# A change to a kernel

A Trainium2 kernel in raw Bass. Each change is traced through the code before it is run; then its result is given, and at the end why.

## The inputs

From the reference program:

~~~python
kernel_name = 'mk_metaformer_d2_conv_nhwc512_r4_d81c88'
~~~

The reference program's inputs, by name, type and shape:

~~~text
x: float32 [4, 32, 32, 128]
L0_conv_qkv_w: float32 [384, 128]
L0_conv_qkv_b: float32 [384]
L0_conv_proj_w: float32 [128, 128]
L0_conv_proj_b: float32 [128]
L0_ffn_router_w: float32 [128, 8]
L0_ffn_w1: float32 [8, 128, 256]
L0_ffn_w2: float32 [8, 256, 128]
L0_ffn_w3: float32 [8, 128, 256]
L1_conv_gamma: float32 [1, 1, 1, 128]
L1_conv_beta: float32 [1, 1, 1, 128]
L1_ffn_router_w: float32 [128, 8]
L1_ffn_router_b: float32 [8]
L1_ffn_w1: float32 [8, 128, 256]
L1_ffn_b1: float32 [8, 256]
L1_ffn_wg: float32 [8, 256, 256]
L1_ffn_bg: float32 [8, 256]
L1_ffn_wv: float32 [8, 256, 256]
L1_ffn_bv: float32 [8, 256]
L1_ffn_w2: float32 [8, 256, 128]
L1_ffn_b2: float32 [8, 128]
~~~

## The kernel

This version passes the check below. Parts that the changes do not touch are left out, as marked.

~~~python
import numpy as np
import concourse.bass as bass
from concourse import mybir
from contextlib import ExitStack
F32 = mybir.dt.float32
F32R = mybir.dt.float32r
BF16 = mybir.dt.bfloat16
I32, U32, U16 = mybir.dt.int32, mybir.dt.uint32, mybir.dt.uint16
ALU = mybir.AluOpType
ACT = mybir.ActivationFunctionType
AXIS_X = mybir.AxisListType.X
P = 128
TOKENS = 4 * 32 * 32
TILES = TOKENS // P
BLOCK = 512
BLOCKS = TOKENS // BLOCK
BT = BLOCK // P
WIN = 64
BW = BLOCK // WIN
HEADS, HD = 16, 8
HP = HEADS // 2
E, FF = 8, 256
FT = FF // P
UNITS = E * FT
GROUPS, MEMBERS = 4, 32
ATT_EPS, TOK_EPS, WHITEN_EPS = 1e-6, 1e-5, 1e-7
NEWTON_STEPS = 3
def constants():
# ... lines 29 to 33 left out
    n = np.arange(WIN)
    place = np.where(d[:, None] < half, n[None, :] // 8, n[None, :] % 8)
    ang = place * inv[:, None]
    cos, sin = np.cos(ang), np.sin(ang) * np.where(d % 2, 1.0, -1.0)[:, None]
    scale = HD ** -0.5
    e = np.arange(E)
    return {
        "ident": np.eye(P),
        "rope": np.concatenate([cos * scale, sin * scale, cos, sin], 1),
        "in_quad": (head[:, None] % 4 == np.arange(4)[None, :]),
        "block_mean": np.full((P, P), 1.0 / BLOCK),
        "same_group": (ch[:, None] // MEMBERS == ch[None, :] // MEMBERS),
        "minus_half": np.full((P, BT), -0.5),
        "first_wins": np.broadcast_to(E - e[None, :], (P, E)),
        "region": np.broadcast_to(REGION * e[None, :], (P, E)),
        "region_end": REGION * e[None, :] + ch[:, None],
        "up_to": np.broadcast_to((e[None, :] <= e[:, None]).reshape(1, E * E), (P, E * E)),
        "slot_no": np.broadcast_to(np.repeat(np.arange(GROUP_MAX), E + 1)[None, :], (P, GROUP_MAX * (E + 1))),
    }
def half_constants():
    one = np.uint16(0x3F80)
    return np.concatenate([np.eye(P), np.triu(np.ones((P, P)), 1), np.ones((P, P))], 1).astype(np.uint16) * one
REGION = TOKENS + P
REGION_ROWS = E * REGION + P
PAIRS = 2 * TOKENS
ROW, GATE_AT, PLACE_AT = 130, 128, 129
OUT_OF_RANGE = 1 << 20
FILL = 16
FILLS = -(-REGION_ROWS // (P * FILL))
UNIT = 8
MOE_GROUPS = (8, 16, 16, 31)
GROUP_AT = tuple(sum(MOE_GROUPS[:g]) for g in range(len(MOE_GROUPS)))
GROUP_MAX = max(MOE_GROUPS)
TILES_MOE = sum(MOE_GROUPS)
REGS = 8
RING = 16
YRING = 4
FLIGHTS = 8
CONST_AT, CONST_WIDTH = {}, 0
for _name, _table in constants().items():
    CONST_AT[_name] = (CONST_WIDTH, _table.shape[1])
    CONST_WIDTH += _table.shape[1]
SMALL_AT, SMALL_WIDTH = {}, 0
for _name, _width in (("qk_bias", 4), ("v_bias", P), ("proj_bias", P), ("router0", E), ("router1", E),
                      ("router1_bias", E), ("gamma", P), ("beta", P), ("b1", UNITS)):
    SMALL_AT[_name] = (SMALL_WIDTH, _width)
    SMALL_WIDTH += _width
PIECES = BLOCKS * BT
BLOCK_STEP = {"a_stats": -8, "a_y": -7, "T": -6, "Q": -5, "Q_turn": -4, "K": -4, "K_turn": -3, "Q0": -3, "Kb0": -2,
              "Q1": -1, "Kb1": -1, "V0": 0, "Vm0": 1, "V1": 2, "Vm1": 3, "J": 7, "J_add": 7, "stats1": 7, "rows": 8, "turn": 9}
UNIT_STEP = {"logits": 10, "route": 11, "gates": 11, "place": 12, "list": 13}
PIECE_STEP = {"S": -1, "max": 0, "sub": 0, "exp": 0, "sum": 1, "norm": 1, "PT": 2, "O": 3}
PUT_STEP = 12
SPLIT_STEP = tuple(3 * e - 6 for e in range(E))
TILE0 = PIECES + 1
FOLD_AT, FOLD_GAP = TILE0 + 22, 5
RAW_AT = 31
WARM_PIECE, WARM_BLOCK, WARM_CHAIN = 8, 6, 3
COV_STEP = {"sum0": 0, "c_stats": 0, "yc": 1, "yturn": 2, "mean": 2, "cov": 3}
HEAD1 = {0: 0, 1: 1, 2: 2, 3: 3, 4: 8, 5: 10, 6: 16, 7: 18}
ROUTE1 = (3, 5, 16, 24)
PUT1 = {0: tuple([4] * 8), 1: tuple(8 + j for j in range(8)), 2: tuple(19 + j for j in range(8)), 3: tuple(27 + 2 * j for j in range(8))}
TILE1 = 8
ORDER = ("up", "Vm0", "Vm1", "O", "S", "J", "V0", "V1", "dn", "out", "xt", "ht",
         "a_y", "Kb0", "Kb1", "rows", "route", "white", "max", "sub", "J_add", "stats1", "a_stats", "Q_turn", "K_turn", "sum", "exp",
         "Q0", "Q1", "norm", "yc", "sum0", "T", "turn", "logits", "gates", "place", "list", "put",
         "PT", "Q", "K", "split", "fold_w", "fold", "c_stats", "yturn", "mean", "cov")
def tile_steps(layer, at):
    for t in range(TILES_MOE):
        T = layer * TILES_MOE + t
        if t % 2 == 0:
            yield at[t] - 1, "xt", layer * PAIRS_MOE + t // 2
        yield at[t], "up", T
        yield at[t] + 1, "ht", T
        yield at[t] + 2, "dn", T
        yield at[t] + 2, "out", T
def first_layer():
    for n in range(BLOCKS):
        for name, s in BLOCK_STEP.items():
            yield BT * n + s, name, n
    for p in range(PIECES):
        for name, s in PIECE_STEP.items():
            yield p + s, name, p
    for u in range(len(MOE_GROUPS)):
        last = BT * (2 * u + 1)
        for name, s in UNIT_STEP.items():
            yield last + s, name, 2 * u + 1 if name == "logits" else u
        for j in range(UNIT):
            yield last + PUT_STEP + (2 * j if u == 3 else j), "put", u * UNIT + j
    for e in range(E):
        yield SPLIT_STEP[e], "split", e
        yield FOLD_AT + FOLD_GAP * e - 2, "fold_w", e
        yield FOLD_AT + FOLD_GAP * e, "fold", e
    yield from tile_steps(0, [TILE0 + t for t in range(TILES_MOE)])
def between():
    for i in range(BLOCKS):
        for name, s in COV_STEP.items():
            yield i + s, name, i
def second_layer():
    for i in range(BLOCKS):
        b, s, gap = BLOCKS + i, HEAD1[i], 1 if i >= 4 else 0
        yield s, "white", i
        yield s + gap + 0.1, "stats1", b
        yield s + 2 * gap + 0.2, "rows", b
        yield s + 1 + 3 * gap, "turn", b
        if b % 2:
            yield s + 1 + 4 * gap, "logits", b
    for u in range(len(MOE_GROUPS)):
        U, s = len(MOE_GROUPS) + u, ROUTE1[u]
        yield s, "route", U
        yield s, "gates", U
        yield s + (u > 0), "place", U
        yield s + (u > 0), "list", U
        for j in range(UNIT):
            yield PUT1[u][j], "put", U * UNIT + j
    yield from tile_steps(1, [TILE1 + t for t in range(TILES_MOE)])
def in_order(steps):
    return [(name, i) for _, _, i, name in sorted((s, ORDER.index(name), i, name) for s, name, i in steps)]
PAIRS_MOE = (TILES_MOE + 1) // 2
LAYER0, MIDDLE, LAYER1 = in_order(first_layer()), in_order(between()), in_order(second_layer())
PAIRED = {"S": (0, 4), "PT": (6,), "Q": (6,), "K": (6,)}
COV_BANKS, UP_BANKS, WHITE_BANKS = (4, 5, 6, 7), (0, 7), (6, 4)
BANK = {"T": 2, "V0": 3, "V1": 3, "turn": 3, "O": 2, "J": 3, "logits": 2, "place": 2, "xt": 1, "ht": 5, "dn": 4, "fold": 6}
TURNS = {**PAIRED, "up": UP_BANKS, "white": WHITE_BANKS, "yturn": COV_BANKS, "mean": COV_BANKS, "cov": COV_BANKS}
SIDE, NEWTON0, NEWTON1 = 3, 6, 7
def bank_fills():
    table, needs, filled, turn, pair_end, single_end = {}, {}, [0] * 8, {}, [0] * 8, [0] * 8
    for name, i in LAYER0 + MIDDLE + LAYER1:
        if name in TURNS:
            banks = TURNS[name]
            b = banks[turn.get(banks, 0) % len(banks)]
            turn[banks] = turn.get(banks, 0) + 1
        elif name in BANK:
            b = BANK[name]
        else:
            continue
        needs[name, i] = [(b, filled[b])] if filled[b] else []
        table[name, i] = (b, filled[b])
        filled[b] += 1
        if name in PAIRED:
            pair_end[b + 1] = filled[b]
            if single_end[b + 1]:
                needs[name, i].append((b + 1, single_end[b + 1]))
                single_end[b + 1] = 0
        elif b % 2:
            single_end[b] = filled[b]
            if pair_end[b]:
                needs[name, i].append((b - 1, pair_end[b]))
                pair_end[b] = 0
    return table, needs
FILL_OF, NEEDS = bank_fills()
def build(nc, x, const, halves, small, att_w, proj_w, w13, w2_0, w1gv, w2_1, gv_bias, b2, place, out):
    ctx = ExitStack()
    with ctx:
        def sb(name, shape, dt=F32):
            return ctx.enter_context(nc.sbuf_tensor(name, shape, dt))
        def sem(name):
            return ctx.enter_context(nc.semaphore(name))
        def after(engine, semaphore, count):
            if count > 0:
                engine.wait_ge(semaphore, count)
        X = sb("X", [P, TILES, P])
        C = sb("C", [P, CONST_WIDTH])
        S = sb("S", [P, SMALL_WIDTH])
        qkv_w = sb("qkv_w", [P, 5, P])
        wo = sb("wo", [P, P])
        half = sb("half", [P, 3 * P], U16)
        before_b = half[:, P:2 * P].bitcast(BF16)
        ones_b = half[:, 2 * P:3 * P].bitcast(BF16)
        att_bias = sb("att_bias", [P, P])
# ... lines 204 to 218 left out
        RAW = FT * (P + 2 * FF)
# ... lines 220 to 238 left out
        where_f = sb("where_f", [P, UNIT, 2])
        where = sb("where", [P, 2, 2 * UNIT], U32)
        ends = sb("ends", [P, E], U32)
        count = sb("count", [P, 2, 2, E])
# ... lines 243 to 250 left out
        row_f, exp_f = sb("row_f", [1, GROUP_MAX]), sb("exp_f", [1, GROUP_MAX])
        todo = sb("todo", [1, 2 * len(MOE_GROUPS), 2, 32], I32)
        with ExitStack() as attention:
            def asb(name, shape):
                return attention.enter_context(nc.sbuf_tensor(name, shape, F32))
            ya = asb("ya", [P, BT, P])
            yaT = [work[:, k, :] for k in (4, 5)]
            Q = asb("Q", [P, BLOCK])
# ... lines 259 to 263 left out
            PT = asb("PT", [P, HP, P])
# ... lines 265 to 273 left out
        def features(i):
            return Wh[0][:, i, :].bitcast(F32)
        def on(n):
            return On if n % 2 else spare[:, 0:BLOCK]
        def sx(p):
            k = p % BT
            return Sx[:, k, :] if k < 3 else spare[:, UNIT * ROW:UNIT * ROW + HEADS * WIN]
        def con(name):
            a, w = CONST_AT[name]
            return C[:, a:a + w]
        def par(name):
            a, w = SMALL_AT[name]
            return S[:, a:a + w]
        ident = con("ident")
        bank = ctx.enter_context(nc.psum_tensor("bank", [P, 8, 512], F32))
# ... lines 289 to 310 left out
        region_set = [sem(f"region_set{l}") for l in range(2)]
        sorted_in = [sem(f"sorted_in{u}") for u in range(2 * len(MOE_GROUPS))]
        row_in = [sem(f"row_in{k}") for k in range(FLIGHTS)]
        y_out = [sem(f"y_out{k}") for k in range(FLIGHTS)]
# ... lines 315 to 317 left out
        TRACE_STEP, FIRST_STEP = 10, 13
        region = [nc.dram_tensor(f"region{l}", (REGION_ROWS, ROW), F32).ap() for l in range(2)]
        results = [nc.dram_tensor(f"results{l}", (PAIRS, P), F32).ap() for l in range(2)]
        by_token = [r.rearrange("(p t k) d -> p t (k d)", p=P, k=2) for r in results]
        def xb(i):
            return X[:, i * BT:(i + 1) * BT, :]
        def over_tiles(row):
            return row.unsqueeze(1).to_broadcast([P, BT, P])
        def unit_rows(U):
            if U < len(MOE_GROUPS):
                return (rows_a, rowbuf[:, :, :].rearrange("p (j k) n -> p j k n", k=2), rows_a, rows_c)[U]
            return rows_b if U % 2 else rows_a
        def rows_reused(engine, U):
            last = {2: 0, 4: 2, 6: 4, 7: 5}.get(U)
            if last is not None:
                engine.wait_ge(sorted_in[last], sorted_count(last))
        def sorted_count(U):
            return 16 * (2 * UNIT + (E if U == len(MOE_GROUPS) - 1 else 0))
        block = ctx.enter_context(nc.Block())
        def wait_full(engine, name, i):
            b, k = FILL_OF[name, i]
            engine.wait_ge(bank_full[b], k + 1)
            return b
        def wait_freed(engine, name, i):
            b, k = FILL_OF[name, i]
            engine.wait_ge(bank_free[b], k + 1)
        def free(name, i):
            return bank_free[FILL_OF[name, i][0]]
        def layer_of(T):
            return T // TILES_MOE
        def wait_rows(engine, T):
            k = T % FLIGHTS
            per = [16 * (1 + layer_of(t)) for t in range(k, T + 1, FLIGHTS)]
            engine.wait_ge(row_in[k], sum(per))
        def wait_written(engine, T):
            engine.wait_ge(y_out[T % FLIGHTS], 16 * (T // FLIGHTS + 1))
        def tile_values(engine, T, what, top):
            layer, t = layer_of(T), T % TILES_MOE
            g = max(k for k, at in enumerate(GROUP_AT) if at <= t)
            first = t - GROUP_AT[g]
            _, values = nc.values_load_multi_w_load_instructions(
                todo[0:1, layer * len(MOE_GROUPS) + g, what, first:first + REGS], engines=(engine,), min_val=0,
                max_val=top, skip_runtime_bounds_check_because="the list is clamped where it is made")
            return values
        raw_at = [RAW_AT + FOLD_GAP * e for e in range(E)]
        def sp_tiles(sp, layer):
            for t in range(TILES_MOE):
                T, k = layer * TILES_MOE + t, (layer * TILES_MOE + t) % RING
                if t in GROUP_AT:
                    U = layer * len(MOE_GROUPS) + GROUP_AT.index(t)
                    if T == 0:
                        sp.wait_ge(sorted_in[1], sorted_count(1))
                    if t == 0:
                        sp.wait_ge(region_set[layer], 16 * (FILLS if layer else 1))
                    sp.wait_ge(sorted_in[U], sorted_count(U))
                    sp.wait_ge(todo_sb, U + 1)
                if t % REGS == 0:
                    starts = tile_values(mybir.EngineType.SP, T, 0, E * REGION)
                    experts = tile_values(mybir.EngineType.SP, T, 1, E - 1) if layer else None
                if T >= RING:
                    wait_written(sp, T - RING)
                if T >= FLIGHTS:
                    wait_rows(sp, T - FLIGHTS)
                if not layer and t in raw_at:
                    e = raw_at.index(t)
                    if e == 0:
                        sp.wait_ge(sorted_in[3], sorted_count(3))
                        sp.dma_start(gv_row, gv_bias).then_inc(ld_gv, 16)
                    else:
                        wait_full(sp, "fold", e - 1)
                    sp.dma_start(raw1, w1gv[e]).then_inc(ld_raw1, 16)
                sp.dma_start(rowbuf[:, k, :], region[layer][bass.ds(starts[t % REGS], P), :])\
                    .then_inc(row_in[T % FLIGHTS], 16)
                if layer:
                    sp.dma_start(b2buf[:, k, :], b2[bass.ds(experts[t % REGS], 1), :].to_broadcast([P, P]))\
                        .then_inc(row_in[T % FLIGHTS], 16)
            for T in range((layer + 1) * TILES_MOE - FLIGHTS, (layer + 1) * TILES_MOE):
                wait_written(sp, T)
        def sp_fetch(sp, layer):
            for i in range(BLOCKS):
                f = layer * BLOCKS + i
                after(sp, x_sum, 2 * (f - 3))
                sp.dma_start(fetched[:, f % 4, :, :], by_token[layer][:, i * BT:(i + 1) * BT, :])\
                    .then_inc(fetched_in[f % 4], 16)
        @block.sync
        def _(sp):
# ... lines 404 to 416 left out
            sp.wait_ge(pad_sb, 2)
            sp.dma_start(region[0][E * REGION:, :], pad[:, :]).then_inc(region_set[0], 16)
            for f in range(FILLS):
                n = min(FILL, REGION_ROWS // P - f * FILL)
                rows_f = region[1][f * P * FILL:f * P * FILL + P * n, :]
                sp.dma_start(rows_f.rearrange("(p r) n -> p r n", p=P), pad[:, :].unsqueeze(1).to_broadcast([P, n, ROW]))\
                    .then_inc(region_set[1], 16)
# ... lines 424 to 426 left out
            sp_fetch(sp, 1)
            for i in range(BLOCKS):
                sp.wait_ge(x_sum, 2 * (BLOCKS + i + 1))
                sp.dma_start(out[:, i * BT:(i + 1) * BT, :], xb(i)).then_inc(stored, 16)
            sp.wait_ge(stored, 16 * BLOCKS)
        def pool_power(s, i):
            pool = nc.gpsimd
            pool.wait_ge(var_sb[s], i + 1)
            after(pool, y_sb[s], BT * (i - 1))
            pool.tensor_tensor(rstd[s][:, i % 2, :], var[s][:, i % 2, :], con("minus_half"), ALU.pow).then_inc(rstd_sb[s], 1)
        def pool_step(name, i):
            pool = nc.gpsimd
            if name == "a_stats":
                pool_power("a", i)
            if name == "split":
                pool.wait_ge(w0h, i + 1)
                pool.tensor_tensor(Wl[0][:, i, :], raw0[:, i % 2, :], Wh[0][:, i, :].bitcast(F32), ALU.subtract)\
                    .then_inc(w0l, 1)
            if name == "T":
                if i == 0:
                    pool.wait_ge(abias_sb, 1)
                pool.wait_ge(y_sb["a"], BT * (i + 1))
                pool.tensor_tensor(xb(i), xb(i), over_tiles(att_bias[:, :]), ALU.add).then_inc(x_bias, 1)
            if name in ("Q0", "Q1"):
                h = int(name[1])
                at = slice(h * BLOCK // 2, (h + 1) * BLOCK // 2)
                wait_freed(pool, "Q", i)
                if i > 0:
                    wait_full(pool, "S", BT * i - 3 + 2 * h)
                pool.tensor_tensor(Q[:, at], tq[:, 0, at], tq[:, 1, at], ALU.add).then_inc(q_m, 1)
            if name == "K_turn":
                wait_freed(pool, "K", i)
                pool.tensor_tensor(kr, tk[:, 0, :], tk[:, 1, :], ALU.add).then_inc(k_r, 1)
            if name == "norm":
                pool.wait_ge(p_rec, i + 1)
                p = sx(i).rearrange("p (h m) -> p h m", h=HEADS)
                pool.tensor_tensor(p, p, srec[:, i % BT, :].unsqueeze(2).to_broadcast([P, HEADS, WIN]), ALU.mult)\
                    .then_inc(p_nrm, 1)
            if name == "stats1":
                pool_power("m", i)
            if name == "white":
                if i == 0:
                    pool.wait_ge(brow_sb, 1)
                pool.wait_ge(y_sb["c"], BT * (i + 1))
                pool.tensor_tensor(xb(i), xb(i), over_tiles(brow[:, :]), ALU.add).then_inc(x_beta, 1)
            if name == "c_stats":
                pool_power("c", i)
            if name == "route":
                if i == 0:
                    pool.wait_ge(ld_place, 16)
                rows_reused(pool, i)
                u = i % len(MOE_GROUPS)
                mine = place_c[:, u * 2 * UNIT:(u + 1) * 2 * UNIT].rearrange("p (t k) -> p t k", k=2)
                pool.tensor_copy(unit_rows(i)[:, :, :, PLACE_AT].bitcast(U32), mine).then_inc(place_sb, 1)
            if name == "put":
                pool_put(i // UNIT, i % UNIT)
            if name == "out":
                T, layer = i, layer_of(i)
                wait_freed(pool, "dn", T)
                if T >= FLIGHTS:
                    wait_written(pool, T - FLIGHTS)
                at = rowbuf[:, T % RING, PLACE_AT:PLACE_AT + 1].bitcast(U32)
                pool.indirect_dma_start(results[layer], bass.IndirectOffsetOnAxis(ap=at, axis=0), ysb[:, T % YRING, :],
                                        None, bounds_check=PAIRS - 1, oob_is_err=False).then_inc(y_out[T % FLIGHTS], 16)
        def pool_put(U, j):
            pool, layer = nc.gpsimd, U // len(MOE_GROUPS)
            if j == 0:
                pool.wait_ge(twin_sb, 2 * U + 2)
                pool.wait_ge(place_sb, U + 1)
                pool.wait_ge(gates_sb, 2 * U + 2)
                pool.wait_ge(where_sb, U + 1)
                if layer:
                    pool.wait_ge(region_set[1], 16 * FILLS)
            for k in range(2):
                at = where[:, U % 2, 2 * j + k:2 * j + k + 1]
                pool.indirect_dma_start(region[layer], bass.IndirectOffsetOnAxis(ap=at, axis=0),
                                        unit_rows(U)[:, j, k, :], None, bounds_check=REGION_ROWS - 1, oob_is_err=False)\
                    .then_inc(sorted_in[U], 16)
            if U == len(MOE_GROUPS) - 1 and j == UNIT - 1:
                pool.wait_ge(ends_sb, 1)
                for e in range(E):
                    pool.indirect_dma_start(region[0], bass.IndirectOffsetOnAxis(ap=ends[:, e:e + 1], axis=0),
                                            pad[:, :], None, bounds_check=REGION_ROWS - 1, oob_is_err=False)\
                        .then_inc(sorted_in[U], 16)
        @block.gpsimd
        def _(pool):
            pool.memset(Vm[:, :, :, :], 0.0).then_inc(setup, 1)
            pool.memset(pad[:, :], 0.0).then_inc(pad_sb, 1)
            pool.wait_ge(pad_sb, 1)
            pool.memset(pad[:, PLACE_AT:PLACE_AT + 1].bitcast(U32), OUT_OF_RANGE).then_inc(pad_sb, 1)
            pool.memset(cov_acc[:, :], 0.0).then_inc(means_set, 1)
            pool.memset(means[:, :], 0.0).then_inc(means_set, 1)
            for l in range(2):
                pool.memset(count[:, l, 0, :], 0.0).then_inc(tables_sb, 1)
                pool.memset(done_t[:, l, 0, :], 0.0).then_inc(tables_sb, 1)
            pool.memset(cum0[:, :], 0.0).then_inc(tables_sb, 1)
            pool.memset(passed[:, :, :], 0.0).then_inc(tables_sb, 1)
            pool.memset(base9[:, :], float(E * REGION)).then_inc(tables_sb, 1)
            pool.memset(todo[:, :, :, :], 0).then_inc(tables_sb, 1)
            pool.memset(member[:, UNIT, :], 0.0).then_inc(tables_sb, 1)
            pool.wait_ge(ld_const, 32)
            for name, i in LAYER0:
                pool_step(name, i)
            for name, i in MIDDLE:
                pool_step(name, i)
            pool.wait_ge(newton, TRACE_STEP)
            pool.tensor_tensor(rstrace[:, :], trace[:, :], con("minus_half")[:, 0:1], ALU.pow).then_inc(wh_ready, 1)
            for name, i in LAYER1:
                pool_step(name, i)
        def pair_width(q):
            first = 2 * (q % PAIRS_MOE)
            return P * (min(TILES_MOE, first + 2) - first)
        def act_step(name, i):
            act = nc.scalar
            if name == "split":
                act.wait_ge(w13_slot[i % 2], 16 * (i // 2 + 1))
                act.activation(Wh[0][:, i, :], raw0[:, i % 2, :], ACT.Copy).then_inc(w0h, 1)
            if name == "fold":
                b = wait_full(act, "fold", i)
                act.activation(Wh[1][:, i, :], bank[:, b, :], ACT.Copy).then_inc(w1h, 1)
            if name == "a_y":
                act.wait_ge(nmr_sb["a"], i + 1)
                if i > 0:
                    wait_full(act, "T", i - 1)
                for k in range(BT):
                    act.activation(ya[:, k, :], X[:, i * BT + k, :], ACT.Identity, bias=nmr["a"][:, i % 2, k:k + 1],
                                   scale=rstd["a"][:, i % 2, k:k + 1]).then_inc(y_sb["a"], 1)
            if name == "T":
                b = wait_full(act, "T", i)
                act.activation(yaT[i % 2], bank[:, b, :], ACT.Copy).then_inc(free("T", i), 1)
            if name in ("Vm0", "Vm1"):
                v = "V" + name[2]
                b, h = wait_full(act, v, i), BW // 2
                half_w = slice(int(name[2]) * h, int(name[2]) * h + h)
                for j in range(4):
                    act.activation(Vm[:, half_w, j, :].rearrange("p w (q j c) -> p w q j c", q=2, j=4)[:, :, :, j, :],
                                   bank[:, b, 0:h * WIN].rearrange("p (w q j c) -> p w q j c", w=h, q=2, j=4)[:, :, :, j, :],
                                   ACT.Copy).then_inc(free(v, i) if j == 3 else v_sb, 1)
            if name in ("Kb0", "Kb1"):
                h = int(name[2])
# ... lines 567 to 583 left out
            if name == "rows":
                u, rows = i // 2, unit_rows(i // 2)
                act.wait_ge(nmr_sb["m"], i + 1)
                if i % 2 == 0:
                    rows_reused(act, u)
                at = BT * (i % 2)
                for k in range(BT):
                    act.activation(rows[:, at + k, 0, 0:P], X[:, (i % BLOCKS) * BT + k, :], ACT.Identity,
                                   bias=nmr["m"][:, i % 2, k:k + 1], scale=rstd["m"][:, i % 2, k:k + 1]).then_inc(y_sb["m"], 1)
                act.wait_ge(y_sb["m"], BT * (i + 1))
                act.activation(rows[:, at:at + BT, 1, 0:P], rows[:, at:at + BT, 0, 0:P], ACT.Copy).then_inc(twin_sb, 1)
            if name == "turn":
                b = wait_full(act, "turn", i)
# ... lines 597 to 600 left out
            if name == "xt":
                w, bias = pair_width(i), float(i // PAIRS_MOE)
                b = wait_full(act, "xt", i)
                if bias:
                    act.activation(xh[:, i % 2, 0:w], bank[:, b, 0:w], ACT.Identity, bias=bias).then_inc(xh_sb, 1)
                else:
                    act.activation(xh[:, i % 2, 0:w], bank[:, b, 0:w], ACT.Copy).then_inc(xh_sb, 1)
            if name == "up":
# ... lines 609 to 612 left out
            if name == "ht":
# ... lines 614 to 616 left out
                act.activation(hT[:, i % 2, :], bank[:, b, 0:FF], ACT.Copy).then_inc(free("ht", i), 1)
            if name == "dn" and layer_of(i) == 0:
                b = wait_full(act, "dn", i)
                if i >= YRING:
# ... lines 621 to 633 left out
        def _(act):
            act.dma_start(qkv_w[:, :, :], att_w).then_inc(ld_att, 16)
            act.dma_start(S[:, :], small).then_inc(ld_small, 16)
            act.dma_start(wo[:, :], proj_w).then_inc(ld_att, 16)
            act.wait_ge(ld_const, 32)
            act.wait_ge(setup, 1)
            for name, i in LAYER0:
                act_step(name, i)
            for name, i in MIDDLE:
                act_step(name, i)
            for name, i in LAYER1:
                act_step(name, i)
        routed = [0]
        def mark(ins):
            ins.then_inc(route, 1)
            routed[0] += 1
            return routed[0]
        def hold(count_):
            nc.vector.wait_ge(route, count_)
        def over_experts(row):
            return row.unsqueeze(2).to_broadcast([P, UNIT, E])
        def pick_first(values, best, first, k):
            v = nc.vector
            hold(mark(v.tensor_reduce(best[:, :], values[:, :, :], AXIS_X, ALU.max)))
            hold(mark(v.tensor_tensor(won[:, :, :], values[:, :, :], over_experts(best[:, :]), ALU.is_equal)))
            hold(mark(v.tensor_tensor(won[:, :, :], won[:, :, :],
                                      con("first_wins").unsqueeze(1).to_broadcast([P, UNIT, E]), ALU.mult)))
            hold(mark(v.tensor_reduce(first[:, :], won[:, :, :], AXIS_X, ALU.max)))
            hold(mark(v.tensor_tensor(chosen[:, :, k, :], won[:, :, :], over_experts(first[:, :]), ALU.is_equal)))
        def dve_norm(s, i, block_, eps_):
            dve, v = nc.vector, nc.vector
            for k in range(BT):
                v.bn_stats(stats[s][:, k, :], X[:, block_ * BT + k, :]).then_inc(st[s], 1)
            for k in range(BT):
                dve.wait_ge(st[s], i * BT + k + 1)
                v.bn_aggr(mv[s][:, i % 2, k, :], stats[s][:, k, :]).then_inc(mv_sb[s], 1)
            dve.wait_ge(mv_sb[s], BT * (i + 1))
            after(dve, rstd_sb[s], i - 1)
            v.tensor_scalar(var[s][:, i % 2, :], mv[s][:, i % 2, :, 1], eps_, None, ALU.add).then_inc(var_sb[s], 1)
        def dve_shift(s, i):
            dve = nc.vector
            dve.wait_ge(rstd_sb[s], i + 1)
            nc.vector.scalar_tensor_tensor(out=nmr[s][:, i % 2, :], in0=mv[s][:, i % 2, :, 0], scalar=-1.0, in1=rstd[s][:, i % 2, :],
                                           op0=ALU.mult, op1=ALU.mult).then_inc(nmr_sb[s], 1)
        def rotate(name, i, dst, col, done):
            b, dve = wait_full(nc.vector, name, i), nc.vector
            for h in range(2):
                table = con("rope")[:, (col + h) * WIN:(col + h + 1) * WIN].unsqueeze(1).to_broadcast([P, BW, WIN])
                nc.vector.scalar_tensor_tensor(
                    out=dst[:, h, :].rearrange("p (w m) -> p w m", w=BW),
                    in0=bank[:, b + h, :].rearrange("p (w m) -> p w m", w=BW),
                    scalar=par("qk_bias")[:, col + h:col + h + 1], in1=table, op0=ALU.add, op1=ALU.mult)\
                    .then_inc(free(name, i) if h else done, 1)
        def dve_step(name, i):
            dve, v = nc.vector, nc.vector
# ... lines 689 to 741 left out
            if name == "stats1":
                wait_freed(dve, "white" if i >= BLOCKS else "J", i % BLOCKS)
                dve_norm("m", i, i % BLOCKS, TOK_EPS)
            if name == "rows":
# ... lines 746 to 752 left out
            if name == "xt":
# ... lines 754 to 756 left out
                if bias:
                    v.scalar_tensor_tensor(out=xl[:, i % 2, 0:w], in0=bank[:, b, 0:w], scalar=float(bias), in1=high,
                                           op0=ALU.add, op1=ALU.subtract).then_inc(free("xt", i), 1)
                else:
                    v.tensor_tensor(xl[:, i % 2, 0:w], bank[:, b, 0:w], high, ALU.subtract).then_inc(free("xt", i), 1)
            if name == "up":
# ... lines 763 to 766 left out
                v.scalar_tensor_tensor(out=hh[:, i % 2, :], in0=sg[:, i % 2, :],
                                       scalar=rowbuf[:, i % RING, GATE_AT:GATE_AT + 1], in1=bank[:, b, FF:2 * FF],
                                       op0=ALU.mult, op1=ALU.mult).then_inc(free("up", i), 1)
            if name == "dn" and layer_of(i) == 1:
                b = wait_full(dve, "dn", i)
                wait_rows(dve, i)
# ... lines 773 to 783 left out
            if name == "mean":
                b = wait_full(dve, "mean", i)
                if i == 0:
                    dve.wait_ge(means_set, 2)
                else:
                    dve.wait_ge(mean_row, i)
                v.scalar_tensor_tensor(out=means[:, :], in0=bank[:, b, 0:P], scalar=ident[:, i:i + 1], in1=means[:, :],
# ... lines 791 to 798 left out
        def dve_sum(f):
            dve, i = nc.vector, f % BLOCKS
            dve.wait_ge(fetched_in[f % 4], 16 * (f // 4 + 1))
            for k in range(2):
                if k:
                    dve.wait_ge(x_sum, 2 * f + 1)
                nc.vector.tensor_tensor(xb(i), xb(i), fetched[:, f % 4, :, k * P:(k + 1) * P], ALU.add).then_inc(x_sum, 1)
        def dve_fold(e):
            dve, v = nc.vector, nc.vector
            if e == 0:
                dve.wait_ge(ld_small, 16)
                v.tensor_scalar(b1_share[:, :], par("b1"), 1.0 / P, None, ALU.mult).then_inc(share_sb, 1)
                dve.wait_ge(ld_gv, 16)
                v.tensor_scalar(gv_row, gv_row, 1.0 / P, None, ALU.mult).then_inc(share_sb, 1)
                dve.wait_ge(share_sb, 1)
            dve.wait_ge(ld_raw1, 16 * (e + 1))
# ... lines 815 to 820 left out
            for t in range(FT):
                v.tensor_scalar(w1[:, t, :], w1[:, t, :], w1_mean[:, 1, t:t + 1], None, ALU.add).then_inc(w1_ready, 1)
        def dve_route(U):
            dve, v = nc.vector, nc.vector
            layer, u = U // len(MOE_GROUPS), U % len(MOE_GROUPS)
            b = wait_full(dve, "logits", 2 * U + 1)
            logits = bank[:, b, 0:UNIT * E].rearrange("p (t e) -> p t e", t=UNIT)
            if U == 0:
                dve.wait_ge(tables_sb, 9)
            if layer:
                v.tensor_tensor(lg1[:, :, :], logits, par("router1_bias").unsqueeze(1).to_broadcast([P, UNIT, E]),
                                ALU.add).then_inc(free("logits", 2 * U + 1), 1)
            else:
                v.tensor_copy(lg1[:, :, :], logits).then_inc(free("logits", 2 * U + 1), 1)
            wait_freed(dve, "logits", 2 * U + 1)
# ... lines 836 to 842 left out
            v.tensor_tensor(expo[:, :, E], top2[:, :], top1[:, :], ALU.subtract).then_inc(diff_sb, 1)
            hold(mark(v.tensor_tensor(base_e[:, :], count[:, layer, u % 2, :], con("region"), ALU.add)))
        def dve_place(U):
            dve, v = nc.vector, nc.vector
            layer, u = U // len(MOE_GROUPS), U % len(MOE_GROUPS)
            b = wait_full(dve, "place", U)
            table = bank[:, b, 0:(UNIT + 1) * E].rearrange("p (t e) -> p t e", e=E)
# ... lines 850 to 853 left out
            wait_freed(dve, "place", U)
            if U == len(MOE_GROUPS) - 1:
                hold(mark(v.tensor_tensor(base_e[:, :], count[:, 0, (u + 1) % 2, :], con("region_end"), ALU.add)))
                v.tensor_copy(ends[:, :], base_e[:, :]).then_inc(ends_sb, 1)
# ... lines 858 to 860 left out
            if U >= 2:
                dve.wait_ge(sorted_in[U - 2], sorted_count(U - 2))
            v.tensor_copy(where[:, U % 2, :].rearrange("p (t k) -> p t k", k=2), where_f[:, :, :]).then_inc(where_sb, 1)
            dve.wait_ge(exp_sb, U + 1)
            if layer:
                hold(mark(v.tensor_reduce(esum[:, :], expo[:, :, 0:E], AXIS_X, ALU.add)))
            else:
                hold(mark(v.tensor_scalar(esum[:, :], expo[:, :, E], 1.0, None, ALU.add)))
            hold(mark(v.reciprocal(erec[:, :], esum[:, :])))
            rows_reused(dve, U)
            gate_to = unit_rows(U)[:, :, :, GATE_AT]
            v.tensor_copy(gate_to[:, :, 0], erec[:, :]).then_inc(gates_sb, 1)
            v.tensor_tensor(gate_to[:, :, 1], erec[:, :], expo[:, :, E], ALU.mult).then_inc(gates_sb, 1)
        def dve_list(U):
            v, layer, g = nc.vector, U // len(MOE_GROUPS), U % len(MOE_GROUPS)
            size, last = MOE_GROUPS[g], g == len(MOE_GROUPS) - 1
            n, done, after_done = count[0:1, layer, (g + 1) % 2, :], done_t[:, layer, g % 2, :], done_t[:, layer, (g + 1) % 2, :]
            home, magic, share = con("region")[0:1, :], 1.5 * 2.0 ** 23, (P - 1) / (2.0 * P)
            hold(mark(v.tensor_scalar(full_t[:, :], n, 1.0 / P, share if last else -share, ALU.mult, ALU.add)))
            hold(mark(v.tensor_scalar(full_t[:, :], full_t[:, :], magic, magic, ALU.add, ALU.subtract)))
            hold(mark(v.tensor_tensor(left_t[:, :], full_t[:, :], done, ALU.subtract)))
            hold(mark(v.tensor_tensor(part[:, :, :], left_t[:, :].unsqueeze(1).to_broadcast([1, E, E]),
                                      con("up_to")[0:1, :].rearrange("p (a b) -> p a b", a=E), ALU.mult)))
            hold(mark(v.tensor_reduce(cum_t[:, :], part[:, :, :], AXIS_X, ALU.add)))
            hold(mark(v.tensor_scalar(cum0[:, 1:E + 1], cum_t[:, :], float(size), None, ALU.min)))
            hold(mark(v.tensor_tensor(quota[:, :], cum0[:, 1:E + 1], cum0[:, 0:E], ALU.subtract)))
            hold(mark(v.tensor_tensor(after_done, done, quota[:, :], ALU.add)))
# ... lines 888 to 901 left out
            hold(mark(v.tensor_reduce(exp_f[:, 0:size], passed[:, 0:size, 1:E + 1], AXIS_X, ALU.add)))
            hold(mark(v.tensor_scalar(exp_f[:, 0:size], exp_f[:, 0:size], float(E - 1), None, ALU.min)))
            hold(mark(v.tensor_scalar(todo[:, U, 0, 0:size], row_f[:, 0:size], float(E * REGION), None, ALU.min)))
            v.tensor_copy(todo[:, U, 1, 0:size], exp_f[:, 0:size]).then_inc(todo_sb, 1)
        @block.vector
        def _(dve):
# ... lines 908 to 915 left out
            def link(ins):
                ins.then_inc(newton, 1)
                step[0] += 1
                dve.wait_ge(newton, step[0])
            dve.wait_ge(newton_ps, 1)
            link(nc.vector.tensor_scalar(mean_c, bank[:, NEWTON0, 0:P], float(BLOCK // BLOCKS), None, ALU.mult))
            link(nc.vector.tensor_tensor(means[0:BLOCKS, :], means[0:BLOCKS, :], mean_c[0:BLOCKS, :], ALU.subtract))
            link(nc.vector.tensor_scalar(minus_mean[:, :], bank[:, NEWTON0, P:P + 1], -float(BLOCK // BLOCKS), None,
                                         ALU.mult))
            scale = (1.0 - WHITEN_EPS) / (TOKENS - 1.0)
# ... lines 926 to 928 left out
            link(nc.vector.scalar_tensor_tensor(out=tmpn, in0=ident, scalar=WHITEN_EPS, in1=tmpn,
                                                op0=ALU.mult, op1=ALU.add))
            link(nc.vector.tensor_scalar(N1, ident, 1.5, None, ALU.mult))
            dve.wait_ge(newton_ps, 2)
            link(nc.vector.scalar_tensor_tensor(out=cov, in0=bank[:, NEWTON1, 0:P], scalar=scale * BLOCK,
# ... lines 934 to 941 left out
            link(nc.vector.reciprocal(rtrace[:, :], trace[:, :]))
            link(nc.vector.tensor_scalar(sig, cov, rtrace[:, 0:1], None, ALU.mult))
            link(nc.vector.scalar_tensor_tensor(out=Pm[:, 0, :], in0=sig, scalar=-0.5, in1=N1,
                                                op0=ALU.mult, op1=ALU.add))
            assert step[0] == FIRST_STEP
            for it in range(NEWTON_STEPS - 1):
                old, new = Pm[:, it % 2, :], Pm[:, (it + 1) % 2, :]
                link(nc.vector.tensor_scalar(tmpn, old, 1.5, None, ALU.mult))
                dve.wait_ge(newton_ps, 3 * it + 4)
                link(nc.vector.tensor_copy(N1, bank[:, NEWTON0, 0:P]))
# ... lines 952 to 967 left out
        def pe_claim(name, i):
            for b, count_ in NEEDS[name, i]:
                nc.tensor.wait_ge(bank_free[b], count_)
            return FILL_OF[name, i][0]
        def warm(b, n):
            for _ in range(n):
                nc.tensor.matmul(bank[:, b, 0:3 * P], before_b, half[:, :].bitcast(BF16), start=True, stop=True)
        def fill_done(name, i):
            return bank_full[FILL_OF[name, i][0]]
        def pe_step(name, i):
# ... lines 978 to 986 left out
            if name in ("Q", "K"):
                b, w = pe_claim(name, i), 0 if name == "Q" else 2
                wait_freed(pe, "T", i)
                mm(bank[:, b, :], qkv_w[:, w, :], yaT[i % 2], start=True, stop=True)
# ... lines 991 to 999 left out
            if name == "S":
# ... lines 1001 to 1004 left out
                for h in range(2):
                    if h:
                        pe.wait_ge(s_half, i + 1)
                    for g in (h, h + 2):
                        r = slice(32 * g, 32 * g + 32)
                        for w in range(2):
                            t = (2 * k + w) * WIN
                            last = mm(bank[w * WIN:(w + 1) * WIN, b + g // 2, h * 256:(h + 1) * 256],
                                      Q[r, t:t + WIN], Kbd[r, 2 * k + w, :, :].rearrange("p j m -> p (j m)"),
                                      start=True, stop=True)
                    last.then_inc(fill_done(name, i) if h else s_half, 1)
            if name == "PT":
                b = pe_claim(name, i)
# ... lines 1018 to 1052 left out
            if name == "turn":
                b, rows, at = pe_claim("turn", i), unit_rows(i // 2), BT * (i % 2)
                if i >= BLOCKS:
                    warm(b, WARM_BLOCK)
                pe.wait_ge(y_sb["m"], BT * (i + 1))
                for k in range(BT):
                    last = nc.tensor.transpose(bank[:, b, k * P:(k + 1) * P], rows[:, at + k, 0, 0:P], ident)
                last.then_inc(fill_done("turn", i), 1)
            if name == "logits":
# ... lines 1062 to 1068 left out
            if name == "place":
                b = pe_claim("place", i)
                pe.wait_ge(member_sb, i + 1)
                m = member[:, :, :].rearrange("p t e -> p (t e)")
                mm(bank[:, b, 0:(UNIT + 1) * E], before_b, m, start=True, stop=False)
                for k in range(1, UNIT + 1):
                    last = mm(bank[:, b, k * E:(UNIT + 1) * E], ones_b, m[:, 0:(UNIT + 1 - k) * E], start=False,
                              stop=(k == UNIT))
                last.then_inc(fill_done("place", i), 1)
# ... lines 1078 to 1083 left out
            if name == "up":
                layer, t = layer_of(i), i % TILES_MOE
                if t in GROUP_AT:
                    pe.wait_ge(todo_sb, layer * len(MOE_GROUPS) + GROUP_AT.index(t) + 1)
                if t % REGS == 0:
                    for k, value in enumerate(tile_values(mybir.EngineType.PE, i, 1, E - 1)):
# ... lines 1090 to 1095 left out
                wait_freed(pe, "xt", pair)
                wh, wl = (w[layer][:, bass.ds(experts[i], 1), :].rearrange("p a n -> p (a n)") for w in (Wh, Wl))
                at = slice((t % 2) * P, (t % 2 + 1) * P)
                high, low = xh[:, pair % 2, at], xl[:, pair % 2, at]
                mm(bank[:, b, :], low, wh, start=True, stop=False)
                mm(bank[:, b, :], high, wh, start=False, stop=False)
                mm(bank[:, b, :], high, wl, start=False, stop=True).then_inc(fill_done("up", i), 1)
            if name == "ht":
                b = pe_claim("ht", i)
# ... lines 1105 to 1108 left out
            if name == "dn":
# ... lines 1110 to 1113 left out
                for ft in range(FT):
                    last = mm(bank[:, b, 0:P], hT[:, i % 2, ft * P:(ft + 1) * P],
                              W2[layer][:, bass.ds(experts[i] * FT + ft, 1), :].rearrange("p a n -> p (a n)"),
                              start=(ft == 0), stop=(ft == FT - 1))
                last.then_inc(fill_done("dn", i), 1)
# ... lines 1119 to 1138 left out
        def pe_fold(e):
            pe, mm = nc.tensor, nc.tensor.matmul
            b = pe_claim("fold", e)
            pe.wait_ge(w1_ready, (FT + 2) * (e + 1))
            pe.wait_ge(share_sb, 2)
            for ht in range(FT):
                mm(bank[:, b, :], raw1[:, ht * P:(ht + 1) * P], raw1[:, FF + ht * 2 * FF:FF + (ht + 1) * 2 * FF],
                   start=(ht == 0), stop=False)
            mm(bank[:, b, :], ident[0:E, e:e + 1].to_broadcast([E, P]), gv_row, start=False, stop=True)\
                .then_inc(fill_done("fold", e), 1)
        @block.tensor
# ... lines 1150 to 1187 left out
def _tokens(x):
    return x.reshape(8, 8, 2, 2, 8, 2, P).transpose(5, 1, 4, 0, 3, 2, 6).reshape(P, TILES, P)
def _image(y):
    return y.reshape(2, 8, 8, 8, 2, 2, P).transpose(3, 1, 5, 4, 2, 0, 6).reshape(4, 32, 32, P)
def _columns(width, at, **arrays):
    table = np.zeros((P, width), np.float32)
    for name, a in arrays.items():
        col, w = at[name]
        table[:a.shape[0], col:col + w] = a
    return table
def _layout(i):
# ... lines 1199 to 1207 left out
    small = _columns(
        SMALL_WIDTH, SMALL_AT,
        qk_bias=np.stack([qb, qb[swapped], kb, kb[swapped]], 1),
        v_bias=np.broadcast_to(vb[by_parity][:, None], (P, P)),
        proj_bias=row(i["L0_conv_proj_b"]),
        router0=i["L0_ffn_router_w"], router1=i["L1_ffn_router_w"], router1_bias=row(i["L1_ffn_router_b"]),
# ... lines 1214 to 1228 left out
def kernel(**inputs):
    import concourse.bacc as bacc
    from concourse.bass_utils import run_bass_kernel_spmd
    arrays = {k: np.ascontiguousarray(v) for k, v in _layout({k: np.asarray(v) for k, v in inputs.items()}).items()}
    nc = bacc.Bacc("TRN2", target_bir_lowering=False, num_devices=1)
    aps = {k: nc.dram_tensor(f"{k}_dram", v.shape, mybir.dt.from_np(v.dtype), kind="ExternalInput").ap() for k, v in arrays.items()}
    out = nc.dram_tensor("out_dram", (P, TILES, P), F32, kind="ExternalOutput").ap()
    build(nc, out=out, **aps)
    r = run_bass_kernel_spmd(nc, [{f"{k}_dram": v for k, v in arrays.items()}], core_ids=[0])
    return _image(r.results[0]["out_dram"])
~~~

## The check

Each version is built for the chip and then run in the instruction-level simulator with its race detector on. The run must end, and the outputs must be finite and agree with the reference within bounds. A version can fail by a data race, a semaphore race, a deadlock, NaN or inf, wrong values, a read of memory that it has not written, or a refusal by the build. The simulator fills memory that was never written with NaN and refuses most reads of bytes that still belong to an earlier tile.

## Change 1, to the kernel above

~~~diff
--- before.py
+++ after.py
@@ -86,14 +86,15 @@
 PUT_STEP = 12
 SPLIT_STEP = tuple(3 * e - 6 for e in range(E))
 TILE0 = PIECES + 1
-FOLD_AT, FOLD_GAP = TILE0 + 22, 5
-RAW_AT = 31
+FOLD_AT, FOLD_GAP = TILE0 + 28, 5
+RAW_AT = 35
 WARM_PIECE, WARM_BLOCK, WARM_CHAIN = 8, 6, 3
 COV_STEP = {"sum0": 0, "c_stats": 0, "yc": 1, "yturn": 2, "mean": 2, "cov": 3}
-HEAD1 = {0: 0, 1: 1, 2: 2, 3: 3, 4: 8, 5: 10, 6: 16, 7: 18}
-ROUTE1 = (3, 5, 16, 24)
-PUT1 = {0: tuple([4] * 8), 1: tuple(8 + j for j in range(8)), 2: tuple(19 + j for j in range(8)), 3: tuple(27 + 2 * j for j in range(8))}
-TILE1 = 8
+HEAD1 = {0: 0, 1: 1, 2: 2, 3: 3.5, 4: 4.6, 5: 6, 6: 13, 7: 15}
+ROUTE1 = (3, 5, 11, 20)
+TILE1 = 7
+PUT1 = {0: (3,) * 6 + (3.65,) * 10, 1: tuple(TILE1 + n // 2 for n in range(16)), 2: tuple(TILE1 + 8 + n for n in range(16)),
+        3: tuple(TILE1 + 24 + n for n in range(16))}
 ORDER = ("up", "Vm0", "Vm1", "O", "S", "J", "V0", "V1", "dn", "out", "xt", "ht",
          "a_y", "Kb0", "Kb1", "rows", "route", "white", "max", "sub", "J_add", "stats1", "a_stats", "Q_turn", "K_turn", "sum", "exp",
          "Q0", "Q1", "norm", "yc", "sum0", "T", "turn", "logits", "gates", "place", "list", "put",
@@ -119,7 +120,8 @@
         for name, s in UNIT_STEP.items():
             yield last + s, name, 2 * u + 1 if name == "logits" else u
         for j in range(UNIT):
-            yield last + PUT_STEP + (2 * j if u == 3 else j), "put", u * UNIT + j
+            for k in range(2):
+                yield last + PUT_STEP + (2 * j + k if u == 3 else j), "put", (u * UNIT + j) * 2 + k
     for e in range(E):
         yield SPLIT_STEP[e], "split", e
         yield FOLD_AT + FOLD_GAP * e - 2, "fold_w", e
@@ -144,8 +146,8 @@
         yield s, "gates", U
         yield s + (u > 0), "place", U
         yield s + (u > 0), "list", U
-        for j in range(UNIT):
-            yield PUT1[u][j], "put", U * UNIT + j
+        for n in range(2 * UNIT):
+            yield PUT1[u][n], "put", U * 2 * UNIT + n
     yield from tile_steps(1, [TILE1 + t for t in range(TILES_MOE)])
 def in_order(steps):
     return [(name, i) for _, _, i, name in sorted((s, ORDER.index(name), i, name) for s, name, i in steps)]
@@ -479,7 +481,7 @@
                 mine = place_c[:, u * 2 * UNIT:(u + 1) * 2 * UNIT].rearrange("p (t k) -> p t k", k=2)
                 pool.tensor_copy(unit_rows(i)[:, :, :, PLACE_AT].bitcast(U32), mine).then_inc(place_sb, 1)
             if name == "put":
-                pool_put(i // UNIT, i % UNIT)
+                pool_put(i // (2 * UNIT), i % (2 * UNIT))
             if name == "out":
                 T, layer = i, layer_of(i)
                 wait_freed(pool, "dn", T)
@@ -488,21 +490,20 @@
                 at = rowbuf[:, T % RING, PLACE_AT:PLACE_AT + 1].bitcast(U32)
                 pool.indirect_dma_start(results[layer], bass.IndirectOffsetOnAxis(ap=at, axis=0), ysb[:, T % YRING, :],
                                         None, bounds_check=PAIRS - 1, oob_is_err=False).then_inc(y_out[T % FLIGHTS], 16)
-        def pool_put(U, j):
+        def pool_put(U, n):
             pool, layer = nc.gpsimd, U // len(MOE_GROUPS)
-            if j == 0:
+            if n == 0:
                 pool.wait_ge(twin_sb, 2 * U + 2)
                 pool.wait_ge(place_sb, U + 1)
                 pool.wait_ge(gates_sb, 2 * U + 2)
                 pool.wait_ge(where_sb, U + 1)
                 if layer:
                     pool.wait_ge(region_set[1], 16 * FILLS)
-            for k in range(2):
-                at = where[:, U % 2, 2 * j + k:2 * j + k + 1]
-                pool.indirect_dma_start(region[layer], bass.IndirectOffsetOnAxis(ap=at, axis=0),
-                                        unit_rows(U)[:, j, k, :], None, bounds_check=REGION_ROWS - 1, oob_is_err=False)\
-                    .then_inc(sorted_in[U], 16)
-            if U == len(MOE_GROUPS) - 1 and j == UNIT - 1:
+            at = where[:, U % 2, n:n + 1]
+            pool.indirect_dma_start(region[layer], bass.IndirectOffsetOnAxis(ap=at, axis=0),
+                                    unit_rows(U)[:, n // 2, n % 2, :], None, bounds_check=REGION_ROWS - 1,
+                                    oob_is_err=False).then_inc(sorted_in[U], 16)
+            if U == len(MOE_GROUPS) - 1 and n == 2 * UNIT - 1:
                 pool.wait_ge(ends_sb, 1)
                 for e in range(E):
                     pool.indirect_dma_start(region[0], bass.IndirectOffsetOnAxis(ap=ends[:, e:e + 1], axis=0),
~~~

### Trace

1. Hunks in order.
 - `FOLD_AT` goes from `TILE0 + 22` to `TILE0 + 28`, and `RAW_AT` from 31 to 35. This moves `fold_w`, `fold` (bank 6) and SP's raw1 loads.
 - `HEAD1`, `ROUTE1`, `TILE1` and `PUT1` change. This moves layer 1's white, stats1, rows, turn, logits, route, place, list, put and tile steps.
 - Layer 0 emits one `put` per (j, k), with index `(u*8+j)*2+k`; unit 3 spreads them one per step.
 - Layer 1 emits 16 puts per unit, with times from `PUT1[u][n]`.
 - `pool_step` divides by `2 * UNIT`.
 - `pool_put(U, n)` issues one indirect DMA per call. It touches `where`, `unit_rows`, `region` and `sorted_in[U]`.

2. Put indexing. The old call used column `2*j+k` and row `[j, k]`; the new one uses `n:n+1` and `[n // 2, n % 2]`. n=0 gives column 0 and row [0,0], n=7 gives 7 and [3,1], n=15 gives 15 and [7,1]. Unit U has indices 16U..16U+15, so `i // 16` returns U. In layer 1, `U * 2 * UNIT + n` agrees, and every `PUT1` tuple has 16 entries (6+10, 16, 16, 16). The increments total 16·16, plus 8·16 of pads for U=3 at n==15, which equals `sorted_count`. The n==0 waits come first in each unit because its times never decrease and ties sort by i. Descriptor source, offset width and bounds keep their form.

3. raw1 loads. `raw_at` is 35, 40, ..., 70. `TILES_MOE` is 8+16+16+31 = 71, so t=70 exists and all eight loads are issued.

4. Can SP and fold block each other? At t=35+5e SP waits for `fold` e-1, at step 61+5(e-1) = 56+5e, and for `wait_written(T - RING)`, tile 19+5e, whose `out` is at 33+19+5e+2 = 54+5e. `fold_w` e, which needs that load, is at 59+5e. Both are earlier. The tile SP is holding back is first wanted by an xt near 66+5e, also later. For e=0 SP waits for `sorted_in[3]`, whose last put is now at 28+12+15 = 55, before `fold_w` 0 at 59. Tile 35's up is at 68. The last fold is at 96 and layer 0's last dn is at 105, so Wh[1] is filled within LAYER0. Bank 6 stays ordered by regenerated `NEEDS`. No cycle here.

5. Layer 1 heads, as (white, stats1, rows, turn):
 - i=0: 0, 0.1, 0.2, 1
 - i=1: 1, 1.1, 1.2, 2
 - i=2: 2, 2.1, 2.2, 3
 - i=3: 3.5, 3.6, 3.7, 4.5
 - i=4: 4.6, 5.7, 6.8, 8.6
 - i=5: 6, 7.1, 8.2, 10
 - i=6: 13, 14.1, 15.2, 17
 - i=7: 15, 16.1, 17.2, 19

 Statistics use slot i%2. `stats1` of i follows `rows` of i-2 everywhere: for i=6, 14.1 against 6.8; for i=5, 7.1 against 3.7. `pool_power` waits `y_sb` for BT*(i-1), so rstd is not rewritten before act has read it, and nmr follows rstd.

6. Logits are at 2, 4.5, 11 and 20; routes at 3, 5, 11 and 20. For U=6 and U=7 both fall on one step, and `ORDER` puts "route" before "logits". Does DVE, blocked in `wait_full(dve, "logits", 2 * U + 1)`, hold up the PE that must fill it? PE runs its own list. At step 11 its work before logits is up 4, dn 2 and ht 3. Their DVE inputs (xt of pair 2 at 10, up 3 at 10, dn 1 at 10) precede route. Turn 5 is at 10. No white, turn or stats1 sits at exactly 11 between route and logits. At step 20 the items are up 13, dn 11, xt of tile 14 and ht 12, all before route in `ORDER`; turn 7 is at 19. The gates sort after logits. Route's counterpart on Pool only copies the place columns. So DVE stalls for a while and is released; the tie is no cycle.

7. Row buffers. U=4 and U=6 share rows_a; U=5 and U=7 share rows_b. Act's rows for i=4 at 6.8 waits for all of `sorted_in[4]`, whose puts are at 3 and 3.65. Rows for i=6 at 15.2 waits for `sorted_in[5]`, whose puts run 7..14. Both complete earlier in order. Was PE's transpose of the old rows finished? A put needs `where_sb`, which needs the logits, which need turn, so `rows_reused` covers that reader too. Pool's place copy and DVE's gates call `rows_reused` as well.

8. `where[:, U % 2]`. Place is at 3, 6, 12 and 21. Each waits for `sorted_in[U - 2]`: U=6 at 12 needs puts ending at 3.65; U=7 at 21 needs puts ending at 14. The full DMA count means the offsets are no longer needed. Place precedes the first put: 3 before 3 by `ORDER`, 6 before 7, 12 before 15, 21 before 31. Route, place and list alternate by unit, so single buffers such as `where_f` and `expo` keep their old sequence.

9. Pool's early puts at 3 wait for DVE's place 4. That needs route, gates and PE's place of step 3, none of which needs Pool's white 3 at 3.5. The ten puts at 3.65 follow stats1 3 on Pool; act's rows 3 at 3.7 can run meanwhile. No loop.

10. Tiles against puts. Tile 0's xt is at 6, after U=4's puts. Tile 8's xt is at 14, and U=5's last two puts are also at 14, with xt earlier in `ORDER`. Does Pool reach them? Pool runs no xt; before those puts it has out 5, depending on dn 5, which sorts before xt. White 6 on Pool is at 13 and needs `y_sb["c"]` from the middle section. So Pool reaches the puts, SP's `sorted_in[5]` wait opens, and the row loads feed xt. Tile 24: xt at 30, last put at 30, out 21 ahead. Tile 40: xt at 46, last put at 46, out 37 ahead. Both resolve alike. Lists at 3, 6, 12, 21 precede up 0, 8, 24, 40 at 7, 15, 31, 47.

11. PSUM banks. `bank_fills` is recomputed from the new order, and white (6, 4) and dn (4) interleave through `pe_claim`. White 7 at 15 follows dn 6 at 15 by `ORDER`. `stats1` still waits for white's freed count after white in order. The Trainium skill's PSUM page makes two engines on one bank and quadrant an error; the full/free counts keep them apart.

12. Parts of dve_step, act_step, dve_route, dve_place and dve_fold are left out, so aliases under raw1 and their waits are not all visible. The raw1 loads move later, and SP's `sorted_in[3]` wait remains.

13. No fault was found. The riskiest new access is U=7's rows overwriting rows_b at 15.2, just after U=5's spread-out puts end at 14; `engine.wait_ge(sorted_in[last], sorted_count(last))` closes it. The same-step xt/put pairs close because Pool never waits on that xt. The forecast is a pass, with residual doubt on hidden waits.

Verdict before the run: it passes the check (chance of passing: 88 in 100).

### Result

The version passed the check.

## Why change 1 passed

A near version deadlocked:

~~~text
DeadlockException: Deadlock detected!
simulate(): machine quiescent with 36 timeline(s) still parked — deadlock:
  core 0 I-14359: parked on SemWait { wait: SyncWait { sync_type: semaphore, id: 179, ant_name: Some("member_sb"), wait_mode: sem_ge_imm, wait_value: Some(7), wait_reg: None }, receive_overhead_ns: 29 }
  core 0 I-2955: parked on SemWait { wait: SyncWait { sync_type: semaphore, id: 112, ant_name: Some("bank_free4"), wait_mode: sem_ge_imm, wait_value: Some(101), wait_reg: None }, receive_overhead_ns: 8 }
[cut]
~~~

From that version to this one:

~~~diff
--- before.py
+++ after.py
@@ -91,6 +91,6 @@
 WARM_PIECE, WARM_BLOCK, WARM_CHAIN = 8, 6, 3
 COV_STEP = {"sum0": 0, "c_stats": 0, "yc": 1, "yturn": 2, "mean": 2, "cov": 3}
-HEAD1 = {0: 0, 1: 1, 2: 2, 3: 3.5, 4: 7, 5: 9, 6: 15, 7: 17}
-ROUTE1 = (3, 5, 12, 20)
+HEAD1 = {0: 0, 1: 1, 2: 2, 3: 3.5, 4: 4.6, 5: 6, 6: 13, 7: 15}
+ROUTE1 = (3, 5, 11, 20)
 TILE1 = 7
 PUT1 = {0: (3,) * 6 + (3.65,) * 10, 1: tuple(TILE1 + n // 2 for n in range(16)), 2: tuple(TILE1 + 8 + n for n in range(16)),
~~~

The easiest place to break is the order of unit 6's routing. `dve_route(6)` waits with `wait_full(dve, "logits", 2 * U + 1)`, for logits 13 (head i=5). PE's place 6 waits `member_sb` for 7. PE runs its list in order, so logits 13 must precede place 6 there.

For i=5 the logits step is `s + 1 + 4 * gap`, that is `s + 5`. Here HEAD1 gives 6, so logits 13 is at 11, route 6 at 11 and place 6 at 12. DVE waits at route, but PE's earlier step-11 items need only DVE work that sorts ahead of it. Unit 7 repeats this: logits 15 and route 7 at 20, place 7 at 21.

The near version had HEAD1 9 and ROUTE1 12: logits 13 at 14, but route 6 at 12 and place 6 at 13. PE parked at place 6 on `member_sb` 7. DVE, which must route the unit first, waited for logits that PE had queued later: a closed cycle. The message prints that wait. The `bank_free4` 101 waiter is likely Pool's `out`, starved by DVE's stalled dn; the message names no engine. The deciding rule comes from the code: each engine executes its sorted list in order and blocks on waits. The line `ROUTE1 = (3, 5, 11, 20)`, together with HEAD1, keeps logits before place.

On a chip. No chip run of this version is shown, and a pass in the simulator leaves that open.

The trace in hindsight. The forecast was right. Step 6 decided it: it found routes and logits tied at 11 and 20 and checked that PE's work ahead of the logits does not need DVE after route. Step 8 gives the places, 12 and 21, though no step states that PE's place must come after its logits, which is what the near version broke. Step 6 has one false phrase: "only copies the place columns"; Pool's route also runs `rows_reused(pool, i)`, waiting on `sorted_in[4]` for U=6 and `sorted_in[5]` for U=7. Both are met by puts issued at 3.65 and 14, before routes at 11 and 20. The other recounted numbers hold. Step 12 left dve_route, dve_place and dve_fold partly open; the pass settles those waits for the simulator.

To carry over. When a change retimes steps in hand-written per-engine schedules, recompute for each unit that the producer (here logits) sits in PE's list before PE's own wait on its consumer's result (here place on `member_sb`), and that PE's work ahead of a tied producer needs nothing DVE does after its wait.
